# A change to a kernel

A Trainium2 kernel in raw Bass. Each change is traced through the code before it is run; then its result is given, and at the end why.

## The inputs

The reference program's inputs, by name, type and shape:

~~~text
x: float32 [64, 32, 512]
itok_B_0_7: int32 [64]
itok_B_2182_4065: int32 [64]
itok_Bx16_0_63: int32 [64, 16]
itok_B_207_1644: int32 [64]
_lenS: int32 [64]
L0_cond_W_sess: float32 [8, 32, 64]
L0_cond_b_sess: float32 [8, 64]
L0_cond_W2: float32 [64, 32]
L0_cond_b2: float32 [32]
L0_ffn_W: float32 [512, 512]
L0_ffn_b: float32 [512]
L0_ffn_Wq: float32 [256, 512]
L0_ffn_Wk: float32 [256, 512]
L0_ffn_A: float32 [8, 16, 512]
L0_ffn_Bm: float32 [8, 512, 16]
L1_cond_Wq: float32 [4096, 512]
L1_cond_Wk: float32 [1024, 512]
L1_cond_Wv: float32 [1024, 512]
L1_cond_Wo: float32 [512, 4096]
L1_cond_q_norm_w: float32 [128]
L1_cond_k_norm_w: float32 [128]
L1_cond_k_cache: float32 [64, 32, 8, 128]
L1_cond_v_cache: float32 [64, 32, 8, 128]
L1_ffn_weight: float32 [512, 512]
L1_ffn_bias: float32 [512]
L1_ffn_gate_w: float32 [8, 512]
L1_ffn_in_channel_scale: float32 [8, 512]
L1_ffn_out_channel_scale: float32 [8, 512]
~~~

## The kernel

This version passes the check below. Parts that the changes do not touch are left out, as marked.

~~~python
import math
from contextlib import ExitStack
import numpy as np
import concourse.bass as bass
from concourse import mybir
F32 = mybir.dt.float32
F32R = mybir.dt.float32r
I32 = mybir.dt.int32
ALU = mybir.AluOpType
ACT = mybir.ActivationFunctionType
AX = mybir.AxisListType
P = 128
B, S, D = 64, 32, 512
BT = P // S
NT = B // BT
DC = D // P
HID = 64
NE, DK, RANK = 8, 32, 16
HQ, HK, HD = 32, 8, 128
REP = HQ // HK
PAGES, PSIZE, NPP = 64, 32, 16
L = NPP * PSIZE
G4 = 4
# ... lines 24 to 29 stand in the diff
PI2_C = 2 * math.pi - PI2_A - PI2_B
ROUND = 12582912.0
def started(turn):
    return not (isinstance(turn, int) and turn == 0)
def split3(pe, out, lhs, rhs, start, stop):
    pe.matmul(out, lhs[0], rhs[0], start=start, stop=False)
    pe.matmul(out, lhs[0], rhs[1], start=False, stop=False)
    return pe.matmul(out, lhs[1], rhs[0], start=False, stop=stop)
def tables(nc, t, d):
    with ExitStack() as ctx:
        def sb(name, shape, dt=F32):
            return ctx.enter_context(nc.sbuf_tensor(name, shape, dt))
        def sem(name):
            return ctx.enter_context(nc.semaphore(name))
        ids_i = sb("ids_i", [P, B], I32)
        counts_i = sb("counts_i", [P, B], I32)
        table_i = sb("table_i", [P, B * NPP], I32)
        frames_i = sb("frames_i", [P, B], I32)
        cached_i = sb("cached_i", [P, B], I32)
        chan_i = sb("chan_i", [P, 1], I32)
        time_i = sb("time_i", [P, DC], I32)
        key_i = sb("key_i", [P, L], I32)
        slots = sb("slots", [P, BT])
        chan_f = sb("chan_f", [P, 1])
        ids_f = sb("ids_f", [P, B])
# ... lines 55 to 68 left out
        block = ctx.enter_context(nc.Block())
        n_loads = [0]
        @block.sync
        def _(sp):
            def everywhere(dst, src):
                return sp.dma_start(dst[:], src.rearrange("(o n) -> o n", o=1).to_broadcast([dst.shape[0], src.shape[0]]))
            everywhere(ids_i, d["ids"]).then_inc(ids_in, 16)
            for dst, src in ((counts_i, d["counts"]), (table_i, d["table"]), (frames_i, d["frames"]),
                             (cached_i, d["cached"])):
                n_loads[0] += 1
                everywhere(dst, src).then_inc(loaded, 16)
# ... lines 80 to 83 left out
            for dst, src in ((t["b2"], d["b2"]), (t["freq"], d["freq"]), (t["qw"], d["qw"]), (t["kw"], d["kw"]),
                             (t["bias0"], d["b0"])):
                everywhere(dst, src).then_inc(t["small_in"], 16)
        @block.vector
        def _(dve):
# ... lines 89 to 93 left out
            def of_tile(dst, src):
                for j in range(BT):
                    rows = slice(j * S, (j + 1) * S)
                    ins = nc.vector.tensor_copy(dst[rows, :], src[rows, :].rearrange("p (t j) -> p t j", j=BT)[:, :, j])
# ... lines 98 to 113 left out
            then(nc.vector.tensor_tensor(t["seen4"][:], slots[:].unsqueeze(1).to_broadcast([P, NT, BT]),
                                         seen[:].unsqueeze(2).to_broadcast([P, NT, BT]), ALU.mult))
# ... lines 116 to 123 left out
            for j in range(G4):
                rows = slice(j * S, (j + 1) * S)
# ... lines 126 to 130 left out
        def _(pool):
# ... lines 132 to 160 left out
def sessions(nc, t, d):
    with ExitStack() as ctx:
        def sb(name, shape, dt=F32):
            return ctx.enter_context(nc.sbuf_tensor(name, shape, dt))
        def ps(name, shape):
            return ctx.enter_context(nc.psum_tensor(name, shape, F32))
        def sem(name):
            return ctx.enter_context(nc.semaphore(name))
        xt = [sb(f"s_xt{i}", [P, D]) for i in range(2)]
        wcur = [sb(f"wcur{i}", [P, BT, HID]) for i in range(2)]
        hid = [[sb(f"hid{i}_{k}", [P, D]) for k in range(2)] for i in range(2)]
        bsel = sb("bsel", [P, NT * 2])
        ypre = sb("ypre", [P, DC, BT, S])
        psH = [[ps(f"psH{i}_{k}", [P, D]) for k in range(2)] for i in range(2)]
# ... lines 175 to 186 left out
        block = ctx.enter_context(nc.Block())
        @block.sync
        def _(sp):
# ... lines 190 to 195 left out
            sp.dma_start(t["w0"][:], d["w0"]).then_inc(t["weights_in"], 16)
            sp.dma_start(t["wqk"][:, :, 0, :], d["wq0"]).then_inc(t["weights_in"], 16)
            sp.dma_start(t["wqk"][:, :, 1, :], d["wk0"]).then_inc(t["weights_in"], 16)
            sp.dma_start(t["wa"][:], d["wa"]).then_inc(t["weights_in"], 16)
            sp.dma_start(t["bm"][:], d["bm"]).then_inc(t["weights_in"], 16)
# ... lines 201 to 204 left out
        def _(pool):
# ... lines 206 to 210 left out
            angle, turn, part = t["angle"], t["turn"], t["part"]
            pool.wait_ge(t["small_in"], 16 * t["smalls"])
            then(nc.gpsimd.tensor_tensor(angle[:], t["pos"][:].unsqueeze(2).to_broadcast([P, NT, HD // 2]),
                                         t["freq"][:].unsqueeze(1).to_broadcast([P, NT, HD // 2]), ALU.mult))
            for quarter, out in ((0.0, t["sin"]), (0.25, t["cos"])):
                then(nc.gpsimd.tensor_scalar(turn[:], angle[:], 1 / (2 * math.pi), quarter, ALU.mult, ALU.add))
                then(nc.gpsimd.tensor_scalar(turn[:], turn[:], ROUND, -ROUND, ALU.add, ALU.add))
                for n, pi2 in enumerate((PI2_A, PI2_B, PI2_C)):
                    then(nc.gpsimd.tensor_scalar(part[:], turn[:], -pi2, None, ALU.mult))
                    then(nc.gpsimd.tensor_tensor(out[:], part[:], (angle if n == 0 else out)[:], ALU.add))
# ... lines 221 to 223 left out
        def _(pe):
            def hidden(tile, u, turn):
# ... lines 226 to 229 left out
                for k in range(2):
                    mm = pe.matmul(psH[u][k][:], wcur[u][:, 2 * k:2 * k + 2, :].rearrange("p j h -> p (j h)"), xt[u][:],
                                   start=True, stop=True)
                mm.then_inc(hid_mm, 1)
            def body(tile, u, turn):
# ... lines 235 to 239 left out
                for c in range(DC):
                    for k in range(2):
                        mm = pe.matmul(psY[u][:, c, 2 * k:2 * k + 2, :], hid[u][k][:, c * P:(c + 1) * P], t["w2"][:],
                                       start=True, stop=True)
                mm.then_inc(y_mm, 1)
# ... lines 245 to 250 left out
        def _(act):
# ... lines 252 to 262 left out
        def _(dve):
            def weights(tile, u):
                if not below(tile, 2):
                    dve.wait_ge(hid_mm, tile - 1)
                dve.wait_ge(t["session_in"], 16 * (tile + 1))
                nc.vector.tensor_tensor(wcur[u][:],
                                        t["wsel"][:, bass.ds(tile, 1), :].to_broadcast([P, BT, HID]),
                                        t["seen4"][:, bass.ds(tile, 1), :].rearrange("p a j -> p (a j)").unsqueeze(2)
                                        .to_broadcast([P, BT, HID]), ALU.mult).then_inc(wcur_ready, 1)
            def body(tile, u, turn):
                if not among_last(tile, 2):
                    weights(tile + 2, u)
                dve.wait_ge(y_mm, tile + 1)
                nc.vector.tensor_tensor(ypre[:], psY[u][:],
                                        t["b2"][:].unsqueeze(1).unsqueeze(1).to_broadcast([P, DC, BT, S]),
                                        ALU.add).then_inc(ypre_ready, 1)
                dve.wait_ge(ypre_ready, tile + 1)
                nc.vector.tensor_tensor(t["yT"][:, :, bass.ds(tile * P, P)].rearrange("p c (b s) -> p c b s", s=S), ypre[:],
                                        t["tmask"][:, :, bass.ds(tile * BT, BT)].unsqueeze(3)
                                        .to_broadcast([P, DC, BT, S]), ALU.mult).then_inc(yT_ready, 1)
                dve.wait_ge(yT_ready, tile + 1)
            dve.wait_ge(bias_mm, 1)
            for i in range(2):
                half = slice(i * HID, (i + 1) * HID)
                nc.vector.tensor_copy(bsel[half, :], psB[half, :].rearrange("p (n i) -> p n i", i=2)[:, :, i])\
                    .then_inc(bias_ready, 1)
            for u in range(2):
                weights(u, u)
            pairs(dve, body)
def layer0(nc, t, d):
    with ExitStack() as ctx:
        def sb(name, shape, dt=F32):
            return ctx.enter_context(nc.sbuf_tensor(name, shape, dt))
        def ps(name, shape):
            return ctx.enter_context(nc.psum_tensor(name, shape, F32))
        def sem(name):
            return ctx.enter_context(nc.semaphore(name))
# ... lines 300 to 339 left out
        block = ctx.enter_context(nc.Block())
        @block.sync
        def _(sp):
# ... lines 343 to 357 left out
        def _(pool):
# ... lines 359 to 365 left out
            for w, ca, sa in ((t["qw"], t["cosq"], t["sinq"]), (t["kw"], t["cosk"], t["sink"])):
                w1 = w[:, 0:half].unsqueeze(1).to_broadcast([P, NT, half])
                w2 = w[:, half:HD].unsqueeze(1).to_broadcast([P, NT, half])
# ... lines 369 to 371 left out
                then(nc.gpsimd.tensor_tensor(t["part"][:], t["sin"][:], w2, ALU.mult))
                then(nc.gpsimd.tensor_scalar(sa[:, :, 0:half], t["part"][:], -1.0, None, ALU.mult))
        @block.tensor
        def _(pe):
            def x1_transposes(tile, u):
# ... lines 377 to 379 left out
                for c in range(DC):
                    mm = pe.transpose(psX[:, c, :], x1[u][:, c * P:(c + 1) * P], t["ident"][:])
                mm.then_inc(xT_mm, 1)
            def body(tile, u, turn):
# ... lines 384 to 387 left out
                for c in range(DC):
                    mm = pe.matmul(psA[:].rearrange("p e r -> p (e r)"), yt[u][:, c, :], t["wa"][:, c, :],
                                   start=(c == 0), stop=(c == DC - 1))
                mm.then_inc(qk_mm, 1)
# ... lines 392 to 401 left out
            pe.wait_ge(t["weights_in"], 16 * 5)
# ... lines 403 to 405 left out
        def _(act):
            def tile_sources(tile, u):
                if not below(tile, 2):
                    act.wait_ge(sum_mm, tile - 1)
                nc.scalar.activation(yt[u][:], t["yT"][:, :, bass.ds(tile * P, P)], ACT.Copy).then_inc(yt_ready, 1)
            def high(tile):
                act.wait_ge(xT_mm, tile + 1)
                nc.scalar.activation(t["xThi"][:, :, bass.ds(tile * P, P)], psX[:], ACT.Copy).then_inc(hi_ready, 1)
            def body(tile, u, turn):
                act.wait_ge(qk_mm, tile + 1)
                nc.scalar.activation(kk[:], psQK[:, 1, :], ACT.Copy, scale=1.0 / math.sqrt(DK)).then_inc(kk_ready, 1)
# ... lines 417 to 421 left out
                nc.scalar.activation(whT[:], psT[:], ACT.Copy).then_inc(whT_ready, 1)
# ... lines 423 to 430 left out
        def _(dve):
            def low(tile):
                dve.wait_ge(hi_ready, tile + 1)
                nc.vector.tensor_tensor(t["xTlo"][:, :, bass.ds(tile * P, P)], psX[:],
                                        t["xThi"][:, :, bass.ds(tile * P, P)].bitcast(F32),
                                        ALU.subtract).then_inc(lo_ready, 1)
# ... lines 437 to 442 left out
            def body(tile, u, turn):
# ... lines 444 to 454 left out
                nc.vector.tensor_tensor(wh[:], psA[:], wn[:].unsqueeze(2).to_broadcast([P, NE, RANK]),
# ... lines 456 to 464 left out
def projections(nc, t, d):
    NQ, NKC = HQ * HD // D, HK * HD // D
    NG = NQ + 2 * NKC
    U = 4
    with ExitStack() as ctx:
        def sb(name, shape, dt=F32):
            return ctx.enter_context(nc.sbuf_tensor(name, shape, dt))
        def ps(name, shape):
            return ctx.enter_context(nc.psum_tensor(name, shape, F32))
        def sem(name):
            return ctx.enter_context(nc.semaphore(name))
# ... lines 476 to 503 left out
        block = ctx.enter_context(nc.Block())
# ... lines 505 to 508 left out
        def _(sp):
# ... lines 510 to 543 left out
        def _(pool):
            nc.gpsimd.memset(eps[:], EPS).then_inc(eps_ready, 1)
            def body(turn, u):
# ... lines 547 to 553 left out
                nc.gpsimd.tensor_tensor(turned[u][:], straight[u % 2][:],
                                        rstd[:, u, :].unsqueeze(2).to_broadcast([P, G4, HD]), ALU.mult)\
# ... lines 556 to 562 left out
        def _(pe):
            def transposes(m, i):
# ... lines 565 to 567 left out
                for h in range(G4):
                    mm = pe.transpose(psTr[i % 2][:, h, :, :].rearrange("p j s -> p (j s)"),
                                      turned[i % U][:, h, :], t["ident"][:])
                mm.then_inc(heads_mm, 1)
            def chunk(g, w, heads):
                pe.wait_ge(wlo_ready, g + 1)
                for tile in range(NT):
                    n = g * NT + tile
                    if heads and not is_first(n, U):
                        pe.wait_ge(parts_ready, n - 3)
                    if not heads:
                        pe.wait_ge(stage_ready, n - 3)
                    cols = slice(tile * P, (tile + 1) * P)
                    for c in range(DC):
                        mm = split3(pe, psP[tile % U][:].rearrange("p h n -> p (h n)"),
                                    (t["xThi"][:, c, cols], t["xTlo"][:, c, cols]),
                                    (whi[w][:, c, :], wlo[w][:, c, :]), c == 0, c == DC - 1)
                    mm.then_inc(proj_mm, 1)
                    if heads and not is_first(n, 2):
# ... lines 587 to 597 left out
        def _(act):
            def weights(g, w, turn):
                act.wait_ge(w_in[w], 16 * (turn + 1))
                if started(turn):
                    act.wait_ge(proj_mm, (g - 1) * NT)
                nc.scalar.activation(whi[w][:], wraw[w][:], ACT.Copy).then_inc(whi_ready, 1)
# ... lines 604 to 613 left out
            def copy_out(turn, u):
# ... lines 615 to 618 left out
                nc.scalar.activation(stage[u % 2][:].rearrange("p j h s -> p h j s"), psTr[u % 2][:], ACT.Copy)\
                    .then_inc(stage_ready, 1)
            def chunk(g, w, turn0, peel):
                weights(g + 1, 1 - w, turn0 + w)
# ... lines 623 to 632 left out
            weights(0, 0, 0)
# ... lines 634 to 640 left out
            weights(NG - 1, 1, NG // 2 - 1)
            with act.Fori(NN // U, NG * NT // U) as turn:
                for u in range(U):
# ... lines 644 to 646 left out
                    nc.scalar.activation(stage[u % 2][:].rearrange("p j h s -> p (j h s)"),
                                         psP[u][:].rearrange("p h n -> p (h n)"), ACT.Copy)\
                        .then_inc(stage_ready, 1)
        @block.vector
        def _(dve):
            def weights(g, w):
                dve.wait_ge(whi_ready, g + 1)
                nc.vector.tensor_tensor(wlo[w][:], wraw[w][:], whi[w][:].bitcast(F32), ALU.subtract)\
                    .then_inc(wlo_ready, 1)
            def norms(turn, u, tile, cos, sin):
# ... lines 657 to 662 left out
                c = cos[:, bass.ds(tile, 1), :].to_broadcast([P, G4, HD])
                s = sin[:, bass.ds(tile, 1), :].to_broadcast([P, G4, HD])
# ... lines 665 to 668 left out
            def chunk(g, w, cos, sin, peel=False):
                weights(g + 1, 1 - w)
# ... lines 671 to 676 left out
            weights(0, 0)
# ... lines 678 to 684 left out
            weights(NG - 1, 1)
def attention(nc, t, d):
    ROWS = REP * S
    NH = HK
# ... lines 689 to 697 left out
    HW = W // 2
    with ExitStack() as ctx:
        def sb(name, shape, dt=F32):
            return ctx.enter_context(nc.sbuf_tensor(name, shape, dt))
        def ps(name, shape):
            return ctx.enter_context(nc.psum_tensor(name, shape, F32))
        def sem(name):
            return ctx.enter_context(nc.semaphore(name))
# ... lines 706 to 750 left out
        block = ctx.enter_context(nc.Block())
        def zero(x, n=1):
            return isinstance(x, int) and x < n
# ... lines 754 to 759 left out
        def _(sp):
# ... lines 761 to 772 left out
                    sp.dma_start(kst[i][:, k, :, :].rearrange("p h n -> p (h n)"),
                                 d["kT"][bass.ds(page, 1), :, :].rearrange("a p n -> (a p) n")).then_inc(k_in[i], 16)
                sp.dma_start(kst[i][:, NPP, :, :].rearrange("p h n -> p (h n)"),
                             d["kTn"][bass.ds(b, 1), :, :].rearrange("a p n -> (a p) n")).then_inc(k_in[i], 16)
                if not early:
                    sp.wait_ge(qlo_ready, b - 1)
                sp.dma_start(qst[i][:], d["qT"][bass.ds(b, 1), :, :].rearrange("a p n -> (a p) n")).then_inc(q_in[i], 16)
            def new_values(g, j):
                b = g * BT + j
                if not zero(b):
                    sp.wait_ge(pv_mm, b * NH)
                src = d["vn"].rearrange("(b s) (q h n) -> h b s q n", s=S, q=HK // G4, h=G4)
                for h in range(G4):
                    sp.dma_start(vnew[h * S:(h + 1) * S, :, h, :],
                                 src[h, bass.ds(b, 1), :, :, :].rearrange("a s q n -> (a s) q n")).then_inc(vnew_in, 16)
            batch(0, 0, True)
            batch(0, 1, True)
            sp.wait_ge(zeroed, 1)
            new_values(0, 0)
            batch(0, 2)
            new_values(0, 1)
            batch(0, 3)
            new_values(0, 2)
            with sp.Fori(1, NG) as g:
                for j in range(BT):
# ... lines 798 to 803 stand in the diff
            copied = pool.alloc_register("copied")
            pool.reg_mov(copied, 0)
            def values(g, j, early=False):
                b, i = g * BT + j, j % 2
                if not early:
                    pool.wait_ge(pv_mm, b * NH - NH)
                nc.gpsimd.tensor_copy(rows[i][:], t["vrows"][:, bass.ds(b, 1), :].rearrange("p a c -> p (a c)"))\
                    .then_inc(rows_ready, 1)
                pool.reg_add(copied, copied, 1)
                pool.wait_ge(zeroed, 1)
                pool.wait_ge(rows_ready, copied)
                gather(i, 0)
            def gather(i, c):
                nc.gpsimd.indirect_dma_start(vst[i][:, c, :], None, d["v"],
                                             bass.IndirectOffsetOnAxis(rows[i][:, c:c + 1], 0)).then_inc(v_in[i], 16)
            def low(g, l):
                m, i, h = g * STEPS + l, l // NH % 2, l % NH
                pool.wait_ge(khi_ready, m + 1)
                nc.gpsimd.tensor_tensor(klo[:, h, :].rearrange("p (k n) -> p k n", n=PSIZE), kst[i][:, :, h, :],
                                        khi[:, h, :].rearrange("p (k n) -> p k n", n=PSIZE).bitcast(F32), ALU.subtract)\
                    .then_inc(klo_ready, 1)
            values(0, 0, True)
            for c in range(1, CH):
                gather(0, c)
            for l in range(SPLIT):
# ... lines 829 to 832 left out
            def group(g, last):
                for l in range(STEPS):
                    if l + SPLIT < STEPS or not last:
                        low(g, l + SPLIT)
                    if (l // NH + 1 < BT or not last) and not zero(g * STEPS + l, NH):
# ... lines 838 to 843 left out
        def _(pe):
            def scores(g, l):
                m, i, h = g * STEPS + l, l // NH % 2, l % NH
                if not zero(m, 2):
                    pe.wait_ge(s_ready, m - 1)
                if l % G4 == G4 - 1 and not zero(m, G4):
# ... lines 850 to 853 left out
                qs = slice(h * ROWS, (h + 1) * ROWS)
                for k in range(2):
                    ks = slice(k * HW, (k + 1) * HW)
                    mm = split3(pe, psS[l % 2][:, k, 0:HW], (qhi[i][:, qs], qlo[i][:, qs]),
                                (khi[:, h, ks], klo[:, h, ks]), True, True)
                mm.then_inc(s_mm, 1)
            def transposes(g, l, last=False):
                m = g * STEPS + l
                pe.wait_ge(p_ready, m + 1)
                if not zero(m, 2):
                    pe.wait_ge(pT_ready, m - 1)
                for c in range(CH):
                    mm = pe.transpose(psT[l % 2][:, c * P:(c + 1) * P], p_sb[:, l % NH, c * P:(c + 1) * P], t["ident"][:])
                mm.then_inc(pT_mm, 1)
# ... lines 868 to 872 left out
            def products(g, l):
# ... lines 874 to 879 left out
                if l % G4 == 0 and not zero(quad, 2):
                    pe.wait_ge(oT_ready, quad - 1)
                pe.wait_ge(pT_ready, m + 1)
                for c in range(CH):
                    mm = pe.matmul(out[:, l % G4, :], vst[i][:, c, h * HD:(h + 1) * HD], pT[l % 4][:, c * P:(c + 1) * P],
                                   start=(l % G4 == 0 and c == 0), stop=False, skip_group_check=True)
                if l % G4 == G4 - 1:
# ... lines 887 to 889 left out
                    for k in range(G4):
                        mm = pe.matmul(out[:, k, :], vnew[:, h // G4, k, :], pTn[l // G4 % 2][:],
                                       start=False, stop=(k == G4 - 1), skip_group_check=True)
                mm.then_inc(pv_mm, 1)
# ... lines 894 to 906 left out
        def _(act):
            def queries(g, j):
                b, i = g * BT + j, j % 2
                act.wait_ge(q_in[i], 16 * (g * (BT // 2) + j // 2 + 1))
                if not zero(b, 2):
                    act.wait_ge(s_mm, b * NH - NH)
                nc.scalar.activation(qhi[i][:], qst[i][:], ACT.Copy).then_inc(qhi_ready, 1)
            def high(g, l):
# ... lines 915 to 917 left out
                if not zero(m, NH):
                    act.wait_ge(s_mm, m - NH + 1)
                nc.scalar.activation(khi[:, h, :].rearrange("p (k n) -> p k n", n=PSIZE), kst[i][:, :, h, :], ACT.Copy)\
# ... lines 921 to 926 left out
            def probs_out(g, l):
                m = g * STEPS + l
                act.wait_ge(pT_mm, m + 1)
                if not zero(m, 4):
                    act.wait_ge(pv_mm, m - 3)
                nc.scalar.activation(pT[l % 4][:], psT[l % 2][:], ACT.Copy).then_inc(pT_ready, 1)
                if l % G4 == G4 - 1:
                    quad = g * QUADS + l // G4
                    act.wait_ge(pTn_mm, quad + 1)
                    if not zero(quad, 2):
                        act.wait_ge(pv_mm, (quad - 1) * G4)
                    nc.scalar.activation(pTn[l // G4 % 2][:], psN, ACT.Copy).then_inc(pTn_ready, 1)
# ... lines 939 to 946 left out
            def group(g, last):
                for l in range(STEPS):
# ... lines 949 to 956 left out
                    if l % G4 == 1 and not zero(g * STEPS + l, G4):
# ... lines 958 to 971 left out
        def _(dve):
            def queries(g, j):
                b, i = g * BT + j, j % 2
                dve.wait_ge(qhi_ready, b + 1)
                nc.vector.tensor_tensor(qlo[i][:], qst[i][:], qhi[i][:].bitcast(F32), ALU.subtract).then_inc(qlo_ready, 1)
                if not zero(b, 2):
# ... lines 978 to 980 left out
            def scores_done(g, l):
# ... lines 982 to 984 left out
                if not zero(m, NH):
# ... lines 986 to 1004 left out
            def output(g, q):
                quad = g * QUADS + q
                dve.wait_ge(pv_mm, (quad + 1) * G4)
                if not zero(quad, 2):
# ... lines 1009 to 1011 left out
            nc.vector.memset(mask[1][:, L:W], 0.0).then_inc(mask_ready, 1)
            queries(0, 0)
            for l in range(AHEAD):
                if l > 1:
                    norm(0, l - 2)
                    norm_new(0, l - 2)
                scores_done(0, l)
                least(0, l)
            def group(g, last):
                for l in range(STEPS):
                    ahead = l + AHEAD < STEPS or not last
                    if l + AHEAD - 2 < STEPS or not last:
                        norm(g, l + AHEAD - 2)
                        if ahead:
                            scores_done(g, l + AHEAD)
                        norm_new(g, l + AHEAD - 2)
                    if ahead:
                        least(g, l + AHEAD)
                    if l % G4 == 0 and not zero(g * STEPS + l):
                        output(g, l // G4 - 1)
                    if l % NH == 1 and (l // NH + 1 < BT or not last):
                        queries(g, l // NH + 1)
            groups(dve, group)
            output(NG - 1, QUADS - 1)
def output_ffn(nc, t, d):
# ... lines 1037 to 1043 stand in the diff
        def ps(name, shape):
            return ctx.enter_context(nc.psum_tensor(name, shape, F32))
# ... lines 1046 to 1053 stand in the diff
        gate = sb("gate", [P, DC, NE])
        in_sc = sb("in_sc", [NE, D])
        out_sc = sb("out_sc", [NE, D])
        bias1 = sb("bias1", [P, D])
        att = sb("att", [P, D])
        attT = sb("attT", [P, DC * P])
        zhi = sb("zhi", [P, DC * P], F32R)
        zlo = sb("zlo", [P, DC * P], F32R)
        rneg = sb("rneg", [P, 1])
        rex = sb("rex", [P, NE])
        rsum = sb("rsum", [P, 1])
        rrec = sb("rrec", [P, 1])
        route = sb("route", [P, NE])
        routeT = sb("routeT", [NE, P])
        x1b = sb("x1b", [P, D])
        psW = [ps(f"psW{i}", [P, D]) for i in range(2)]
        psF = ps("psF", [P, D])
# ... lines 1071 to 1076 stand in the diff
        sign_ready = sem("o_sign_ready")
        oT_high = sem("o_oT_high")
        oT_low = sem("o_oT_low")
        wo_mm = sem("o_wo_mm")
        att_ready = sem("o_att_ready")
        attT_mm = sem("o_attT_mm")
        attT_ready = sem("o_attT_ready")
        logit_mm = sem("o_logit_mm")
        rneg_ready = sem("o_rneg_ready")
        rex_ready = sem("o_rex_ready")
        rrec_ready = sem("o_rrec_ready")
        route_ready = sem("o_route_ready")
        routeT_mm = sem("o_routeT_mm")
        routeT_ready = sem("o_routeT_ready")
        in_mm = sem("o_in_mm")
        z_ready = sem("o_z_ready")
        zhi_ready = sem("o_zhi_ready")
        zlo_ready = sem("o_zlo_ready")
        out_mm = sem("o_out_mm")
        osc_ready = sem("o_osc_ready")
        ffn_mm = sem("o_ffn_mm")
        scaled = sem("o_scaled")
        biased = sem("o_biased")
        fin_ready = sem("o_fin_ready")
        x1_in = sem("o_x1_in")
# ... lines 1102 to 1108 stand in the diff
            body(0, 0)
            body(1, 1)
            with eng.Fori(1, NT // 2) as pair:
                for u in range(2):
                    body(pair * 2 + u, u)
        @block.sync
        def _(sp):
            def raw_heads(tile, i):
# ... lines 1117 to 1136 stand in the diff
                sp.dma_start(x1b[:], d["wb"][:, c, :]).then_inc(wb_in, 16)
            sp.wait_ge(sign_ready, 2 * DC)
            def body(tile, u):
                for i in range(2):
                    sp.wait_ge(oT_low, tile * PARTS + 2 * i + 2)
                    raw_heads(tile + 1, i)
                if not zero(tile):
                    sp.wait_ge(fin_ready, tile)
                    sp.dma_start(d["out"][bass.ds((tile - 1) * P, P), :], att[:]).then_inc(fin_out, 16)
                sp.dma_start(x1b[:], d["x1"][bass.ds(tile * P, P), :]).then_inc(x1_in, 16)
            body(0, 0)
            with sp.Fori(1, NT - 1) as tile:
                body(tile, 0)
            sp.wait_ge(fin_ready, NT - 1)
            sp.dma_start(d["out"][(NT - 2) * P:(NT - 1) * P, :], att[:]).then_inc(fin_out, 16)
            sp.dma_start(x1b[:], d["x1"][(NT - 1) * P:NT * P, :]).then_inc(x1_in, 16)
            sp.wait_ge(fin_ready, NT)
            sp.dma_start(d["out"][(NT - 1) * P:NT * P, :], att[:]).then_inc(fin_out, 16)
            sp.wait_ge(fin_out, 16 * NT)
        @block.gpsimd
        def _(pool):
            pool.wait_ge(weights_in, 16 * 4)
            def add(tile):
                pool.wait_ge(scaled, tile + 1)
                nc.gpsimd.tensor_tensor(att[:], att[:], bias1[:], ALU.add).then_inc(biased, 1)
                pool.wait_ge(biased, tile + 1)
                pool.wait_ge(x1_in, 16 * (tile + 1))
                nc.gpsimd.tensor_tensor(att[:], att[:], x1b[:], ALU.add).then_inc(fin_ready, 1)
            add(0)
            with pool.Fori(1, NT) as tile:
                add(tile)
        @block.tensor
        def _(pe):
            def product(tile, u, k):
                if k % 4 == 0:
# ... lines 1172 to 1180 stand in the diff
                if k == 1:
                    pe.wait_ge(att_ready, tile + 1)
                    if not zero(tile):
                        pe.wait_ge(osc_ready, tile)
                    for c in range(DC):
                        mm = pe.transpose(psF[:, c * P:(c + 1) * P], att[:, c * P:(c + 1) * P], t["ident"][:])
                    mm.then_inc(attT_mm, 1)
                if k == 3:
                    pe.wait_ge(attT_ready, tile + 1)
                    for c in range(DC):
                        mm = pe.matmul(psF[:, 0:NE], attT[:, c * P:(c + 1) * P], gate[:, c, :],
                                       start=(c == 0), stop=(c == DC - 1))
                    mm.then_inc(logit_mm, 1)
                if k == 6:
                    pe.wait_ge(route_ready, tile + 1)
                    pe.transpose(psF[0:NE, 0:P], route[:], t["ident"][:]).then_inc(routeT_mm, 1)
                if k == 8:
                    pe.wait_ge(routeT_ready, tile + 1)
                    for c in range(DC):
                        mm = pe.matmul(psF[:, c * P:(c + 1) * P], in_sc[:, c * P:(c + 1) * P], routeT[:],
                                       start=True, stop=True)
                    mm.then_inc(in_mm, 1)
                if k == 11:
                    pe.wait_ge(zlo_ready, tile + 1)
                    pe.matmul(psF[:], routeT[:], out_sc[:], start=True, stop=True).then_inc(out_mm, 1)
                    if not zero(tile):
                        pe.wait_ge(scaled, tile)
                    for c in range(DC):
# ... lines 1209 to 1215 stand in the diff
            pe.wait_ge(sign_ready, 2 * DC)
            def body(tile, u):
                for k in range(16):
                    product(tile, u, k)
                    ffn(tile - 1, k)
            body(1, 1)
            with pe.Fori(1, NT // 2) as pair:
                for u in range(2):
                    body(pair * 2 + u, u)
            for k in range(12):
# ... lines 1226 to 1239 stand in the diff
                for j in range(BT):
                    ins = nc.scalar.activation(oThi[:, q * HP:(q + 1) * HP, j * S:(j + 1) * S], src[:, j, :, :], ACT.Copy)
                ins.then_inc(oT_high, 1)
            def ffn(tile, u, k):
                if k == 0:
                    act.wait_ge(wo_mm, (tile + 1) * PARTS)
                    if not zero(tile):
                        act.wait_ge(fin_out, 16 * tile)
                    nc.scalar.activation(att[:], psW[u][:], ACT.Copy).then_inc(att_ready, 1)
                if k == 1:
                    act.wait_ge(attT_mm, tile + 1)
                    if not zero(tile):
                        act.wait_ge(zlo_ready, tile)
                    nc.scalar.activation(attT[:], psF[:], ACT.Copy).then_inc(attT_ready, 1)
                if k == 2:
                    act.wait_ge(rneg_ready, tile + 1)
                    nc.scalar.activation(rex[:], psF[:, 0:NE], ACT.Exp, bias=rneg[:, 0:1], accum_out=rsum[:, 0:1])\
                        .then_inc(rex_ready, 1)
                if k == 3:
                    act.wait_ge(routeT_mm, tile + 1)
                    nc.scalar.activation(routeT[:], psF[0:NE, 0:P], ACT.Copy).then_inc(routeT_ready, 1)
                if k == 4:
                    act.wait_ge(z_ready, tile + 1)
                    if not zero(tile):
                        act.wait_ge(ffn_mm, tile)
                    nc.scalar.activation(zhi[:], attT[:], ACT.Copy).then_inc(zhi_ready, 1)
                if k == 5:
                    act.wait_ge(out_mm, tile + 1)
                    nc.scalar.activation(att[:], psF[:], ACT.Copy).then_inc(osc_ready, 1)
# ... lines 1269 to 1274 stand in the diff
                for k in range(6):
                    ffn(tile, u, k)
                    for q in range(PARTS):
                        if after[q] == k and not (isinstance(tile, int) and tile >= NT - 2):
                            high(tile + 2, u, q)
            body(0, 0)
            body(1, 1)
            with act.Fori(1, NT // 2 - 1) as pair:
                for u in range(2):
                    body(pair * 2 + u, u)
            body(NT - 2, 0)
# ... lines 1286 to 1297 stand in the diff
                src = raw[i][:].rearrange("p (j h s) -> p j h s", j=BT, s=S)[:, :, (q % 2) * HP:(q % 2 + 1) * HP, :]
                for j in range(BT):
                    at = (slice(None), slice(q * HP, (q + 1) * HP), slice(j * S, (j + 1) * S))
                    ins = nc.vector.tensor_tensor(oTlo[at], src[:, j, :, :], oThi[at].bitcast(F32), ALU.subtract)
# ... lines 1302 to 1307 stand in the diff
                dve.wait_ge(sign_ready, 2 * c + 1)
                nc.vector.scalar_tensor_tensor(out=wb[:, c, :], in0=x1b[:], scalar=0.0, in1=att[:],
                                               op0=ALU.is_gt, op1=ALU.subtract).then_inc(sign_ready, 1)
                dve.wait_ge(sign_ready, 2 * c + 2)
            for q in range(PARTS):
                low(1, q)
            def ffn(tile, k):
                if k == 2:
                    dve.wait_ge(logit_mm, tile + 1)
                    nc.vector.tensor_reduce(rneg[:], psF[:, 0:NE], AX.X, ALU.max, negate=True).then_inc(rneg_ready, 1)
                    dve.wait_ge(rex_ready, tile + 1)
                    nc.vector.reciprocal(rrec[:], rsum[:]).then_inc(rrec_ready, 1)
                    dve.wait_ge(rrec_ready, tile + 1)
                    nc.vector.tensor_scalar(route[:], rex[:], rrec[:, 0:1], None, ALU.mult).then_inc(route_ready, 1)
                if k == 3:
                    dve.wait_ge(in_mm, tile + 1)
                    nc.vector.tensor_tensor(attT[:], psF[:], attT[:], ALU.mult).then_inc(z_ready, 1)
                if k == 4:
                    dve.wait_ge(zhi_ready, tile + 1)
                    nc.vector.tensor_tensor(zlo[:], attT[:], zhi[:].bitcast(F32), ALU.subtract).then_inc(zlo_ready, 1)
                if k == 5:
                    dve.wait_ge(ffn_mm, tile + 1)
                    dve.wait_ge(osc_ready, tile + 1)
                    nc.vector.tensor_tensor(att[:], psZ[:], att[:], ALU.mult).then_inc(scaled, 1)
            after = {0: 2, 1: 3, 2: 4, 3: 5}
            def body(tile, u):
                for k in range(2, 6):
                    ffn(tile, k)
                    for q in range(PARTS):
# ... lines 1337 to 1345 left out
def adaln_ffn_program(nc, d):
    with ExitStack() as ctx:
        def sb(name, shape, dt=F32):
            return ctx.enter_context(nc.sbuf_tensor(name, shape, dt))
# ... lines 1350 to 1355 left out
        with ExitStack() as early:
            def sbe(name, shape, dt=F32):
                return early.enter_context(nc.sbuf_tensor(name, shape, dt))
# ... lines 1359 to 1362 left out
            with ExitStack() as first:
                def sbf(name, shape, dt=F32):
                    return first.enter_context(nc.sbuf_tensor(name, shape, dt))
                t["w2"] = sbf("w2", [P, 2 * S])
                t["b2"] = sbf("b2", [P, S])
                t["bs"] = sbf("bs", [8, 2, HID])
                t["bias0"] = sbf("bias0", [P, D])
                t["freq"] = sbf("freq", [P, HD // 2])
                t["qw"] = sbf("qw", [P, HD])
                t["kw"] = sbf("kw", [P, HD])
                t["onehot"] = sbf("onehot", [8, B])
                t["wrows"] = sbf("wrows", [P, NT], I32)
                t["wsel"] = sbf("wsel", [P, NT, HID])
                t["seen4"] = sbf("seen4", [P, NT, BT])
                t["tmask"] = sbf("tmask", [P, DC, B])
                t["pos"] = sbf("pos", [P, NT])
                for name in ("angle", "turn", "part", "sin", "cos"):
                    t[name] = sbf(name, [P, NT, HD // 2])
                t["yT"] = sbf("yT", [P, DC, B * S])
                t["w0"] = sbf("w0", [P, DC, D])
                t["wqk"] = sbf("wqk", [P, DC, 2, NE * DK])
                t["wa"] = sbf("wa", [P, DC, NE * RANK])
                t["bm"] = sbf("bm", [NE * RANK, D])
                t["small_in"] = first.enter_context(nc.semaphore("small_in"))
                t["smalls"] = 9
                t["session_in"] = first.enter_context(nc.semaphore("session_in"))
                t["weights_in"] = first.enter_context(nc.semaphore("weights_in"))
                tables(nc, t, d)
# ... lines 1391 to 1396 stand in the diff
    import concourse.bacc as bacc
    from concourse.bass_utils import run_bass_kernel_spmd
    def flat(name, shape):
        return np.asarray(inputs[name]).reshape(shape)
    def by_chunk(w):
        w = np.asarray(w)
        return w.T.reshape(-1, P, w.shape[0]).transpose(1, 0, 2)
    wqkv = np.concatenate([np.asarray(inputs[f"L1_cond_{n}"]) for n in ("Wq", "Wk", "Wv")])
    freq = (1.0 / np.float32(THETA) ** (np.arange(0, HD, 2, dtype=np.float32) / np.float32(HD))).astype(np.float32)
    arrays = {
        "x": flat("x", (B * S, D)),
        "ids": flat("itok_B_0_7", (B,)),
        "frames": flat("itok_B_2182_4065", (B,)),
        "table": flat("itok_Bx16_0_63", (B * NPP,)),
        "cached": flat("itok_B_207_1644", (B,)),
        "counts": flat("_lenS", (B,)),
        "freq": freq,
        "w_sess": flat("L0_cond_W_sess", (8 * S, HID)),
        "b_sess": flat("L0_cond_b_sess", (8, HID)),
        "w2": flat("L0_cond_W2", (HID, S)),
        "b2": flat("L0_cond_b2", (S,)),
        "w0": by_chunk(inputs["L0_ffn_W"]),
        "b0": flat("L0_ffn_b", (D,)),
        "wq0": by_chunk(inputs["L0_ffn_Wq"]),
# ... lines 1421 to 1428 left out
        "wo": flat("L1_cond_Wo", (D, HQ, HD)).transpose(2, 1, 0),
        "wb": by_chunk(inputs["L1_ffn_weight"]),
        "b1": flat("L1_ffn_bias", (D,)),
        "gate": by_chunk(inputs["L1_ffn_gate_w"]),
        "in_sc": flat("L1_ffn_in_channel_scale", (NE, D)),
        "out_sc": flat("L1_ffn_out_channel_scale", (NE, D)),
# ... lines 1435 to 1439 left out
    for name, shape in (("x1", (B * S, D)), ("qT", (B, HD, HQ * S)), ("kTn", (B, HD, HK * S)),
                        ("vn", (B * S, HK * HD)), ("oT", (B, HD, HQ * S))):
# ... lines 1442 to 1446 left out
~~~

## The check

Each version is built for the chip and then run in the instruction-level simulator with its race detector on. The run must end, and the outputs must be finite and agree with the reference within bounds. A version can fail by a data race, a semaphore race, a deadlock, NaN or inf, wrong values, a read of memory that it has not written, or a refusal by the build. The simulator fills memory that was never written with NaN and refuses most reads of bytes that still belong to an earlier tile.

## Change 1, to the kernel above

~~~diff
--- before.py
+++ after.py
@@ -24,6 +24,7 @@
 THETA, EPS = 10000.0, 1e-6
 SCALE = 1.0 / math.sqrt(HD)
 MASKED = -1e30
+WO_PIECE = 4
 BIG = 3e38
 PI2_A = 6.28125
 PI2_B = 4058 / 2**21
@@ -798,6 +799,10 @@
                     batch(g, j)
                     new_values(g, j - 1)
             new_values(NG, -1)
+            for k in range(HQ // 2 // WO_PIECE):
+                heads = slice(k * WO_PIECE, (k + 1) * WO_PIECE)
+                sp.dma_start(t["wo_first"][:, heads, :].rearrange("p h n -> p (h n)"),
+                             d["wo"][:, heads, :].rearrange("p h n -> p (h n)")).then_inc(t["wo_first_in"], 16)
         @block.gpsimd
         def _(pool):
             nc.gpsimd.memset(vnew[:], 0.0).then_inc(zeroed, 1)
@@ -1037,7 +1042,7 @@
     PARTS = 4
     HP = HQ // PARTS
     HR = HQ // 2
-    WR = 4
+    WR = WO_PIECE
     with ExitStack() as ctx:
         def sb(name, shape, dt=F32):
             return ctx.enter_context(nc.sbuf_tensor(name, shape, dt))
@@ -1046,8 +1051,10 @@
         def sem(name):
             return ctx.enter_context(nc.semaphore(name))
         wohi = sb("wohi", [P, HQ, D], F32R)
-        wolo = sb("wolo", [P, HQ, D], F32R)
-        raw = [sb(f"raw{i}", [P, WR * D]) for i in range(2)]
+        place = [t["wo_first_at"], nc.sbuf_base]
+        wo = [t["wo_first"], sb("wo_second", [P, HQ // 2, D])]
+        wolo = [nc.alloc_sbuf_tensor_at(f"wolo{i}", [P, HQ // 2, D], F32R, offset=place[i]) for i in range(2)]
+        raw = [sb(f"raw{i}", [P, HR * P]) for i in range(2)]
         oThi = sb("oThi", [P, HQ, P], F32R)
         oTlo = sb("oTlo", [P, HQ, P], F32R)
         wb = sb("wb", [P, DC, D], F32R)
@@ -1071,6 +1078,7 @@
         psZ = ps("psZ", [P, D])
         weights_in = sem("o_weights_in")
         raw_in = [sem(f"o_raw_in{i}") for i in range(2)]
+        wo_in = [sem(f"o_wo_in{k}") for k in range(HR // WR)]
         wo_high = sem("o_wo_high")
         wo_low = sem("o_wo_low")
         wb_in = sem("o_wb_in")
@@ -1102,7 +1110,11 @@
         fin_out = sem("o_fin_out")
         block = ctx.enter_context(nc.Block())
         NW = HQ // WR
-        RAW0 = 16 * NW // 2
+        NH2 = NW // 2
+        def piece(k):
+            i, at = k // NH2, slice(k % NH2 * WR, (k % NH2 + 1) * WR)
+            return [w[:, part, :].rearrange("p h n -> p (h n)")
+                    for w, part in ((wo[i], at), (wohi, slice(k * WR, (k + 1) * WR)), (wolo[i], at))]
         def zero(x, n=1):
             return isinstance(x, int) and x < n
         def tiles(eng, body):
@@ -1117,20 +1129,16 @@
                 src = d["oT"].rearrange("(t j) p (q n) -> t q p j n", j=BT, q=2)
                 sp.dma_start(raw[i][:].rearrange("p (j n) -> p j n", j=BT),
                              src[bass.ds(tile, 1), i, :, :, :].rearrange("a p j n -> (a p) j n")).then_inc(raw_in[i], 16)
-            for k in range(NW):
-                if k >= 2:
-                    sp.wait_ge(wo_low, k - 1)
-                sp.dma_start(raw[k % 2][:].rearrange("p (h n) -> p h n", n=D), d["wo"][:, k * WR:(k + 1) * WR, :])\
-                    .then_inc(raw_in[k % 2], 16)
-                if k == 1:
-                    sp.dma_start(gate[:], d["gate"]).then_inc(weights_in, 16)
-                    sp.dma_start(in_sc[:], d["in_sc"]).then_inc(weights_in, 16)
-                    sp.dma_start(out_sc[:], d["out_sc"]).then_inc(weights_in, 16)
-                    sp.dma_start(bias1[:], d["b1"].rearrange("(o n) -> o n", o=1).to_broadcast([P, D]))\
-                        .then_inc(weights_in, 16)
             for i in range(2):
-                sp.wait_ge(wo_low, NW - 1 + i)
                 raw_heads(0, i)
+            for k in range(NH2, NW):
+                sp.dma_start(piece(k)[0], d["wo"][:, k * WR:(k + 1) * WR, :].rearrange("p h n -> p (h n)"))\
+                    .then_inc(wo_in[k - NH2], 16)
+            sp.dma_start(gate[:], d["gate"]).then_inc(weights_in, 16)
+            sp.dma_start(in_sc[:], d["in_sc"]).then_inc(weights_in, 16)
+            sp.dma_start(out_sc[:], d["out_sc"]).then_inc(weights_in, 16)
+            sp.dma_start(bias1[:], d["b1"].rearrange("(o n) -> o n", o=1).to_broadcast([P, D]))\
+                .then_inc(weights_in, 16)
             for c in range(DC):
                 if c:
                     sp.wait_ge(sign_ready, 2 * c)
@@ -1172,9 +1180,11 @@
                     pe.wait_ge(oT_low, tile * PARTS + k // 4 + 1)
                 if k == 0 and not zero(tile, 2):
                     pe.wait_ge(att_ready, tile - 1)
+                if zero(tile) and k % (WR // 2) == 0:
+                    pe.wait_ge(wo_low, k // (WR // 2) + 1)
                 for h in (2 * k, 2 * k + 1):
-                    mm = split3(pe, psW[u][:], (oThi[:, h, :], oTlo[:, h, :]), (wohi[:, h, :], wolo[:, h, :]),
-                                h == 0, h == HQ - 1)
+                    mm = split3(pe, psW[u][:], (oThi[:, h, :], oTlo[:, h, :]),
+                                (wohi[:, h, :], wolo[h // HR][:, h % HR, :]), h == 0, h == HQ - 1)
                 if k % 4 == 3:
                     mm.then_inc(wo_mm, 1)
             def ffn(tile, k):
@@ -1209,7 +1219,6 @@
                         pe.matmul(psZ[:], zhi[:, c * P:(c + 1) * P], wb[:, c, :], start=(c == 0), stop=False)
                         mm = pe.matmul(psZ[:], zlo[:, c * P:(c + 1) * P], wb[:, c, :], start=False, stop=(c == DC - 1))
                     mm.then_inc(ffn_mm, 1)
-            pe.wait_ge(wo_low, NW)
             for k in range(16):
                 product(0, 0, k)
             pe.wait_ge(weights_in, 16 * 4)
@@ -1226,14 +1235,17 @@
                 ffn(NT - 1, k)
         @block.scalar
         def _(act):
-            for k in range(NW):
-                act.wait_ge(raw_in[k % 2], 16 * (k // 2 + 1))
-                nc.scalar.activation(wohi[:, k * WR:(k + 1) * WR, :].rearrange("p h n -> p (h n)"), raw[k % 2][:],
-                                     ACT.Copy).then_inc(wo_high, 1)
+            def weights(k):
+                if k < NH2:
+                    act.wait_ge(t["wo_first_in"], 16 * NH2)
+                else:
+                    act.wait_ge(wo_in[k - NH2], 16)
+                src, high_part, _ = piece(k)
+                nc.scalar.activation(high_part, src, ACT.Copy).then_inc(wo_high, 1)
             def high(tile, u, q):
                 i = q // 2
                 if q % 2 == 0:
-                    act.wait_ge(raw_in[i], RAW0 + 16 * (tile + 1))
+                    act.wait_ge(raw_in[i], 16 * (tile + 1))
                 if not zero(tile):
                     act.wait_ge(wo_mm, (tile - 1) * PARTS + q + 1)
                 src = raw[i][:].rearrange("p (j h s) -> p j h s", j=BT, s=S)[:, :, (q % 2) * HP:(q % 2 + 1) * HP, :]
@@ -1269,6 +1281,8 @@
             after = {0: 1, 1: 3, 2: 4, 3: 5}
             for q in range(PARTS):
                 high(0, 0, q)
+                for k in range(q * NW // PARTS, (q + 1) * NW // PARTS):
+                    weights(k)
             for q in range(PARTS):
                 high(1, 1, q)
             def body(tile, u):
@@ -1286,12 +1300,10 @@
             body(NT - 1, 1)
         @block.vector
         def _(dve):
-            for k in range(NW):
+            def weights(k):
                 dve.wait_ge(wo_high, k + 1)
-                part = slice(k * WR, (k + 1) * WR)
-                nc.vector.tensor_tensor(wolo[:, part, :].rearrange("p h n -> p (h n)"), raw[k % 2][:],
-                                        wohi[:, part, :].rearrange("p h n -> p (h n)").bitcast(F32), ALU.subtract)\
-                    .then_inc(wo_low, 1)
+                src, high_part, low_part = piece(k)
+                nc.vector.tensor_tensor(low_part, src, high_part.bitcast(F32), ALU.subtract).then_inc(wo_low, 1)
             def low(tile, q):
                 i = q // 2
                 dve.wait_ge(oT_high, tile * PARTS + q + 1)
@@ -1302,6 +1314,8 @@
                 ins.then_inc(oT_low, 1)
             for q in range(PARTS):
                 low(0, q)
+                for k in range(q * NW // PARTS, (q + 1) * NW // PARTS):
+                    weights(k)
             for c in range(DC):
                 dve.wait_ge(wb_in, 16 * (c + 1))
                 nc.vector.tensor_scalar(att[:], x1b[:], 0.0, None, ALU.is_lt).then_inc(sign_ready, 1)
@@ -1391,6 +1405,9 @@
                 sessions(nc, t, d)
                 layer0(nc, t, d)
             projections(nc, t, d)
+        t["wo_first_at"] = nc.sbuf_base
+        t["wo_first"] = sb("wo_first", [P, HQ // 2, D])
+        t["wo_first_in"] = ctx.enter_context(nc.semaphore("wo_first_in"))
         attention(nc, t, d)
         output_ffn(nc, t, d)
 def kernel(**inputs):
~~~

### Trace

**Step 1. The diff in order.**
- Constants: `WO_PIECE = 4`, and `WR = WO_PIECE` in `output_ffn`.
- Attention, SP: 4 added DMAs into `t["wo_first"]`, each adding 16 to `wo_first_in`.
- `output_ffn` buffers: `wolo` becomes two aliases at `place[0]` and `place[1]`, over `wo_first` and `wo_second`; `raw` is `[P, HR*P]`.
- Semaphores: `wo_in[0..3]` are new. `RAW0` goes; `NH2` and `piece(k)` come.
- SP: `raw_heads(0, i)` comes first, then pieces 4 to 7, then the small loads. The `wo_low` waits go.
- PE: the wait for `wo_low` NW is replaced by one per piece in tile 0; `wolo[h // HR]` is the operand.
- ACT and DVE: `weights(k)` is interleaved with `high(0, 0, q)` and `low(0, q)`.
- Program: `wo_first_at`, `wo_first` and `wo_first_in` are created before attention.

**Step 2. Shapes.** HQ=32 and WR=4 give NW=8, NH2=4. Attention runs `range(32 // 2 // 4)`, four DMAs over heads 0..3, 4..7, 8..11, 12..15. `piece(0)` takes `wo[0]` heads 0..3 and `wohi` 0..3; `piece(3)` takes 12..15; `piece(4)` takes `wo[1]` 0..3 and `wohi` 16..19; `piece(7)` takes `wo[1]` 12..15 and `wohi` 28..31. Each is [128, 2048] after the rearrange. PE reads `wolo[h // 16][:, h % 16, :]`: h=15 gives half 0 slot 15, h=16 gives half 1 slot 0. All agree.

**Step 3. Does the alias match its source?** `place` is evaluated after `wohi` and before `wo_second`, so `nc.sbuf_base` there is where `wo_second` should start. `t["wo_first_at"] = nc.sbuf_base` stands directly before `sb("wo_first", ...)`. Both halves are 16*512*4 = 32768 bytes. If allocation rounded a start up, the alias would lie a few bytes low; the tensors before `wo_first` are in lines 1350 to 1355, left out. `wohi` is 65536 bytes, so it introduces no odd size itself. The Trainium skill does not say how the allocator rounds, and nothing printed shows a mismatch. If the placed allocation moved the base, the second call would leave it at `place[1]` + 32768, exactly the end of `wo_second`.

**Step 4. Is the subtraction in place safe?** `tensor_tensor(low_part, src, high_part.bitcast(F32), ALU.subtract)` reads and writes the same 4-byte elements in the same order. The Trainium skill gives `tensor_tensor` no two-port mode, so the split-halves hazard does not arise, and the overlap is exact, not shifted. All three operands cover 128 partitions of SBUF from partition 0. ACT reads `src` before `wo_high`, and DVE does `dve.wait_ge(wo_high, k + 1)`, so the overwrite follows the read. The F32R handle is written in full by these eight instructions.

**Step 5. Load completion.** For k<4 ACT waits `wo_first_in` for 64, the total of four DMAs, so sharing a semaphore cannot let a partial arrival through. For k≥4 each piece has its own semaphore and waits for 16. `wo_first_in` and `wo_first` live in `ctx`, so both outlast attention even if the transfers are still in flight at the block's end. DVE inherits arrival through `wo_high`.

**Step 6. Who used the bytes of `wo_first` before?** They lay under the `early` tensors of the previous phases. Attention's own buffers already took over such bytes in the passing code, with loads at the start of its SP stream; the new DMAs stand at that stream's end, after `new_values(NG, -1)`. No attention buffer overlaps it, because `wo_first` is allocated first in the enclosing stack. The tail of `projections` is left out.

**Step 7. Removed waits at SP.** The `wo_low` waits protected `raw` as weight staging. `raw` now holds only heads. `raw_heads(0, 0)` and `raw_heads(0, 1)` are its first writes in the block. Tile 1 refills wait `oT_low` 2 and 4, after DVE has read quarters 0,1 and 2,3, each after ACT through `oT_high`. `raw_in[i]` counts 16 for tile 0 and 32 for tile 1; `16 * (tile + 1)` matches the removal of `RAW0`, which was 64.

**Step 8. Is `d["oT"]` complete when SP reads it at once?** Formerly the same read came after `wo_low` waits. Those ordered only weight work inside this block; no semaphore of `output_ffn` was incremented by an attention store. Any ordering with the stores therefore came from attention's end or the block boundary, which still precedes this read. The store waits are in omitted lines.

**Step 9. PE in tile 0.** At k=0 the waits are `oT_low` 1 and `wo_low` 1; k=2 waits 2; k=8 waits `oT_low` 3 and `wo_low` 5; k=14 waits 8. Piece p holds heads 4p..4p+3, used at k=2p and 2p+1, so every read follows its piece. Later tiles follow tile 0 on PE, which has seen 8.

**Step 10. Cycles?** ACT: high q, then weights 2q and 2q+1. DVE: low q, then weights 2q and 2q+1, in the same order. ACT needs no PE progress until `high(1, 1, 0)`, which wants `wo_mm` 1; PE needs `oT_low` 1 and `wo_low` 2, already on their way. SP waits on nothing before the `wb` loop, and DVE reaches the sign work after its weights. No cycle.

**Step 11. Scratch `att` in the sign loop.** DVE writes `att` there, while ACT writes it in `ffn(0, 0, 0)` after `wo_mm` 4, which does not depend on the signs. Can ACT get there early? It must first pass `high(1, 1, q)`, waiting `raw_in[i]` for 32, and SP issues that load only after `sp.wait_ge(sign_ready, 2 * DC)`. That chain closes it. `x1b` for tile 0 is loaded after the same wait.

**Step 12. Space.** In `output_ffn`, the old two full arrays plus raw were 131072+16384 bytes; the new set is 65536+32768+32768+16384, equal. Attention gains 32768 bytes. Visible there: `kst` 34816, `khi` and `klo` 34816, queries about 24576, `vst` 32768, `vnew` 4096, `p_sb` about 17408, `pT` 8192, masks and `pTn` about 5400: about 162000, so about 195000 with `wo_first`, against about 212800. Declarations at 706 to 750 and the outer tensors are left out, so the total cannot be formed; a further array of `p_sb`'s size would nearly exhaust it. The waits around `p_sb` with period NH fit a single such array.

**Step 13. Weighing.** No fault follows from the printed lines. The riskiest new access is the in-place write of `wolo[0]` over `wo_first`, closed by `act.wait_ge(t["wo_first_in"], 16 * NH2)` and `dve.wait_ge(wo_high, k + 1)`. What remains open is attention's space and allocator rounding. The forecast is a pass, with a build refusal for space as the next likeliest result.

Verdict before the run: it passes the check (chance of passing: 80 in 100).

### Result

The version passed the check.

## Why change 1 passed

A near version failed with a semaphore race:

~~~text
SemaphoreRace: Activation (I-10938) waits for semaphore $191 o_wo_in >= 16, which can be met by SP (I-10257) (incremented it to 16) and also by SP (I-10260) (incremented it to 64): on hardware the wait may pass after either.
~~~

From that version to this one:

~~~diff
--- before.py
+++ after.py
@@ -1079,5 +1079,5 @@
         weights_in = sem("o_weights_in")
         raw_in = [sem(f"o_raw_in{i}") for i in range(2)]
-        wo_in = sem("o_wo_in")
+        wo_in = [sem(f"o_wo_in{k}") for k in range(HR // WR)]
         wo_high = sem("o_wo_high")
         wo_low = sem("o_wo_low")
@@ -1134,5 +1134,5 @@
             for k in range(NH2, NW):
                 sp.dma_start(piece(k)[0], d["wo"][:, k * WR:(k + 1) * WR, :].rearrange("p h n -> p (h n)"))\
-                    .then_inc(wo_in, 16)
+                    .then_inc(wo_in[k - NH2], 16)
             sp.dma_start(gate[:], d["gate"]).then_inc(weights_in, 16)
             sp.dma_start(in_sc[:], d["in_sc"]).then_inc(weights_in, 16)
@@ -1238,7 +1238,7 @@
             def weights(k):
                 if k < NH2:
-                    act.wait_ge(t["wo_first_in"], 16 * (k + 1))
+                    act.wait_ge(t["wo_first_in"], 16 * NH2)
                 else:
-                    act.wait_ge(wo_in, 16 * (k - NH2 + 1))
+                    act.wait_ge(wo_in[k - NH2], 16)
                 src, high_part, _ = piece(k)
                 nc.scalar.activation(high_part, src, ACT.Copy).then_inc(wo_high, 1)
~~~

The easiest place to break is the load of `wo_second`. SP issues four DMAs back to back (pieces 4 to 7) with no wait between them, and ACT converts each piece as soon as its wait passes. In the near version all four used one `wo_in`, and `weights(4)` waited with `act.wait_ge(wo_in, 16 * (k - NH2 + 1))`, which is 16. The message says that this wait can be met by I-10257, which brought the count to 16, or by I-10260, which brought it to 64. These are likely the DMAs of pieces 4 and 7, the first and last of the four.

The rule comes from the Trainium skill's DMA page as well as the message: each SDMA engine posts its own +1 and the DMAs' writes are not ordered, so increments of later DMAs can fill an earlier count. On a chip ACT could then read a piece that has not fully landed; not run there.

This version gives each piece its own semaphore, `.then_inc(wo_in[k - NH2], 16)`, and waits with `act.wait_ge(wo_in[k - NH2], 16)`. The first half keeps one semaphore but waits for the full total, `16 * NH2` = 64, which only all four DMAs together can reach. DVE writes the alias `wolo` only after `wo_high`, so it inherits that arrival.

The trace in hindsight. The forecast was right. Step 5 decided it: a separate semaphore per piece in the second half. Step 3 rested on how the allocator places and rounds, step 6 on the unprinted tail of `projections` and step 8 on unprinted store waits; step 12 could not form attention's total. The pass settles that the build finds the space and that the simulator saw no overlap fault or early read of `oT`. The final weighing named one of the two waits that differ from the near version, `act.wait_ge(t["wo_first_in"], 16 * NH2)`, but left out its counterpart on `wo_in[k - NH2]`, which replaces the wait that the message reports.

To carry over. When a change puts several DMAs in flight at once, check that each wait on their semaphore that can pass while some of them are still in flight is for the full total of all of them, or that each DMA has its own semaphore; a count partway through a shared one does not then say which transfer landed.
